# A change to a kernel

A Trainium2 kernel in Tile for eight cores. Each change is traced through the code before it is run; then its result is given, and at the end why.

## The kernel

This version passes the check below. Parts that the changes do not touch are left out, as marked.

~~~python
from concourse import mybir
import concourse.bass as bass
BF = mybir.dt.bfloat16
F32 = mybir.dt.float32
# ... lines 5 to 10 stand in the diff
LNEXP = "natural_log_exp_and_others"
GELU = "gelu_and_others"
def input_shard_spec():
    r = ("core_a", "core_b", "hbm")
    return {
        "x": (r, None, None, None),
        "L0_ffn_Wg": (r, None, None),
        "L0_ffn_Wu": (r, None, None),
        "L0_ffn_Wd": (r, None, None),
    }
# ... lines 21 to 27 stand in the diff
        h = ins[n]
        return h[tuple(slice(None) for _ in h.shape)]
    def t(shape, dt, name):
        return sb.tile(shape, dt, name=name)
    cnt = [0]
    def pm(name, tag="m", bufs=4):
        cnt[0] += 1
        return ps.tile([128, 512], F32, name=f"{name}{cnt[0]}", tag=tag, bufs=bufs)
    def ptw():
        cnt[0] += 1
        return ps.tile([128, 1024], BF, name=f"tw{cnt[0]}", tag="tw", bufs=1)
    def pw():
        cnt[0] += 1
        return ps.tile([128, 1024], BF, name=f"w{cnt[0]}", tag="w", bufs=1)
    def px(name):
        cnt[0] += 1
        return ps.tile([128, 1024], F32, name=f"{name}{cnt[0]}", tag="x", bufs=1)
    def mm(out, lhsT, rhs, start, stop):
        return T.matmul(out, lhsT=lhsT, rhs=rhs, start=start, stop=stop, skip_group_check=True)
    def act(out, in_, func, **kw):
        return A.activation(out=out, in_=in_, func=func, **kw)
# ... lines 49 to 59 stand in the diff
    psel = t([96, 6, 2, 32], BF, "psel")
    G.memset(psel[:], 0.0)
# ... lines 62 to 78 stand in the diff
        nc.sync.dma_start(out=qkvn[:, i], in_=ap(f"L0_attn_{n}_w").rearrange("(h d) k -> d h k", h=2))
        G.dma_start(out=bqkv[0:1, i * 256:i * 256 + 256], in_=ap(f"L0_attn_{n}_b").unsqueeze(0))
    on = t([128, 2, 256], BF, "on")
    nc.sync.dma_start(out=on[:], in_=ap("L0_attn_o_w").rearrange("(h d) k -> d h k", h=2))
    ob = t([1, 256], BF, "ob")
    G.dma_start(out=ob[:], in_=ap("L0_attn_o_b").unsqueeze(0))
    fcn = t([128, 8, 256], BF, "fcn")
    nc.sync.dma_start(out=fcn[:], in_=ap("L0_attn_fc_w").rearrange("(c d) k -> d c k", d=128))
    fcb = t([1, 1024], BF, "fcb")
    G.dma_start(out=fcb[:], in_=ap("L0_attn_fc_b").unsqueeze(0))
    pjn = t([128, 2, 1024], BF, "pjn")
    nc.sync.dma_start(out=pjn[:], in_=ap("L0_attn_proj_w").rearrange("(h d) k -> d h k", h=2))
    pjb = t([1, 256], BF, "pjb")
# ... lines 92 to 99 stand in the diff
    Sdn = t([128, 2, 512], BF, "Sdn")
    for e in range(2):
        nc.sync.dma_start(out=Wgn[:, e], in_=ap("L0_ffn_Wg")[e].rearrange("(c d) k -> d c k", d=128))
        nc.sync.dma_start(out=Wun[:, e], in_=ap("L0_ffn_Wu")[e].rearrange("(c d) k -> d c k", d=128))
    nc.sync.dma_start(out=Sgn[:], in_=ap("L0_ffn_Sg").rearrange("(c d) k -> d c k", d=128))
    nc.sync.dma_start(out=Sun[:], in_=ap("L0_ffn_Su").rearrange("(c d) k -> d c k", d=128))
# ... lines 106 to 200 stand in the diff
            d = dst[:, kh, 0:148]
            if wi is None:
                evac(kh, d, s)
            elif kh == 0:
                V.tensor_scalar(out=d, in0=s, scalar1=lnT[:, wi:wi + 1], scalar2=lnT[:, wi + 2:wi + 3], op0=ALU.mult, op1=ALU.add)
            else:
# ... lines 207 to 218 stand in the diff
        for j in range(4):
            mm(zB[32 * j:32 * j + 32, :], xnT[:, kh, 128:160], wqkv[:, kh, 256:768], False, kh == 1)
    for kh in range(2):
        mm(zV[:, 0:256], xnT[:, kh, 0:128], wqkv[:, kh, 512:768], False, kh == 1)
    for j in range(4):
        mm(zV[32 * j:32 * j + 32, 256:320], ones1[:, 128:160], bqkv[:, 64 * j:64 * j + 64], True, False)
# ... lines 225 to 276 stand in the diff
        T.transpose(pt[:, kh * 128:kh * 128 + 128], atA[:, kh * 128:kh * 128 + 128], idt[:])
    T.transpose(pt[0:64, 256:384], atB[:], idt[:])
# ... lines 279 to 359 stand in the diff
        k = cc.remote_dma_broadcast_einops(hna[0:74, 0:8, :], hn[:, 0, :], remote_sem=s, repeat="R p f -> S p R f")
        k = cc.remote_dma_broadcast_einops(hna[74:128, 0:8, :], hn[0:54, 1, :], remote_sem=s, repeat="R p f -> S p R f")
# ... lines 362 to 368 stand in the diff
            mm(lg[:, g], hnT[:, kh, g * 74:g * 74 + 74], gaT[:, kh], kh == 0, kh == 1)
    nmx = t([74, 2], F32, "nmx")
    V.tensor_reduce(out=nmx[:], in_=lg, axis=AX, op=ALU.max, negate=True)
    ex = t([74, 2, 16], F32, "ex")
    sm = t([74, 2], F32, "sm")
    for g in range(2):
        act(ex[:, g], lg[:, g], AF.Exp, bias=nmx[:, g:g + 1], accum_out=sm[:, g:g + 1])
    V.reciprocal(out=sm[:], in_=sm[:])
    wt = t([74, 2, 8, 2, 2], BF, "wt")
    smb = sm[:].unsqueeze(2).to_broadcast([74, 2, 16])
    wf = t([74, 2, 16], F32, "wf")
    V.tensor_tensor(out=wf[:], in0=ex[:], in1=smb, op=ALU.mult)
    hi = wt[:, :, :, 0, :]
    V.tensor_copy(out=hi, in_=wf[:].rearrange("p g (s e) -> p g s e", e=2))
    V.tensor_tensor(out=wt[:, :, :, 1, :], in0=wf[:].rearrange("p g (s e) -> p g s e", e=2), in1=hi, op=ALU.subtract)
    pt = ptw()
    for g in range(2):
        T.transpose(pt[0:32, g * 74:g * 74 + 74], wt[:, g].rearrange("p s t e -> p (s t e)"), idt[0:74, 0:74])
    wT = t([32, 148], BF, "wT")
    V.tensor_copy(out=wT[:], in_=pt[0:32, 0:148])
    key = t([4, 8, 148], BF, "key")
    with tc.collective(replica_groups=ALL, shared_outs=[key[:]], sems=1) as cc:
# ... lines 391 to 401 stand in the diff
        G.affine_select(out=sel[:], in_=sel[:], pattern=[[-1, 2], [0, 64]], compare_op=ALU.not_equal, fill=1.0, base=b, channel_multiplier=1)
    blk = t([128, 128], BF, "blk")
    G.memset(blk[:], 0.0)
    G.memset(blk[0:64, 0:64], 1.0)
    G.memset(blk[64:128, 64:128], 1.0)
    ji = t([128, 1], I32, "ji")
    G.iota(ji[0:64], pattern=[[0, 1]], base=0, channel_multiplier=1)
    G.iota(ji[64:128], pattern=[[0, 1]], base=0, channel_multiplier=1)
    jf = t([128, 1], F32, "jf")
    V.tensor_copy(out=jf[:], in_=ji[:])
# ... lines 412 to 414 left out
    V.tensor_scalar(out=ti[:], in0=ji[:], scalar1=24, scalar2=1 << 23, op0=ALU.logical_shift_left, op1=ALU.bitwise_or)
    V.tensor_scalar(out=th0[:], in0=ti[:].bitcast(F32), scalar1=1.0, scalar2=None, op0=ALU.mult)
    nz = t([128, 1], F32, "nz")
    V.tensor_scalar(out=nz[:], in0=jf[:], scalar1=0.5, scalar2=None, op0=ALU.is_gt)
    V.tensor_tensor(out=th0[:], in0=th0[:], in1=nz[:], op=ALU.mult)
    n1 = t([128, 1], F32, "n1")
    V.tensor_scalar(out=n1[:], in0=jf[:], scalar1=1.5, scalar2=-0.25, op0=ALU.is_gt, op1=ALU.mult)
    V.tensor_scalar(out=n1[:], in0=n1[:], scalar1=1.0, scalar2=None, op0=ALU.add)
    V.tensor_tensor(out=de[:], in0=th0[:], in1=n1[:], op=ALU.mult)
    dB = t([128, 4, 128], BF, "dB")
    V.tensor_scalar(out=dB[:, 0], in0=blk[:], scalar1=de[:], scalar2=None, op0=ALU.mult)
    W2 = t([128, 4, 2], BF, "W2")
    for i in range(1, 4):
        V.tensor_scalar(out=dB[:, i], in0=blk[:], scalar1=3.0 / 64 ** i, scalar2=None, op0=ALU.mult)
    for i in range(4):
        V.tensor_copy(out=W2[:, i], in_=dB[:, i, 0:128:64])
    cj = t([128, 4], F32, "cj")
    base = 1.0
    cfin = 1.0 - sum(3.0 / 64 ** i for i in range(1, 4))
    for i in range(1, 4):
        V.tensor_scalar(out=cj[:, i:i + 1], in0=jf[:], scalar1=3.0 / 64 ** i, scalar2=1.0 - sum(3.0 / 64 ** q for q in range(1, i)), op0=ALU.mult, op1=ALU.add)
    id4 = idt[0:4, 0:4]
# ... lines 437 to 440 left out
    G.affine_select(out=tri[:], in_=tri[:], pattern=[[1, 128]], compare_op=ALU.is_ge, fill=0.0, base=0, channel_multiplier=-1)
    ioi = t([128, 148], I32, "ioi")
    G.iota(ioi[:], pattern=[[1, 148]], base=1, channel_multiplier=0)
    iob = t([128, 148], BF, "iob")
    G.tensor_copy(out=iob[:], in_=ioi[:])
    selc = t([18, 9, 2, 64], BF, "selc")
    G.memset(selc[:], 0.0)
    G.affine_select(out=selc[:].rearrange("p c e j -> p (c e) j"), in_=selc[:].rearrange("p c e j -> p (c e) j"), pattern=[[-1, 18], [0, 64]], compare_op=ALU.not_equal, fill=1.0, base=0, channel_multiplier=1)
    selq = t([4, 2, 64], BF, "selq")
    G.memset(selq[:], 0.0)
    for b in (0, -2):
        G.affine_select(out=selq[:, :, 21], in_=selq[:, :, 21], pattern=[[-1, 2]], compare_op=ALU.not_equal, fill=1.0, base=b, channel_multiplier=1)
    is1 = t([128, 1], F32, "is1")
    G.memset(is1[0:64], 0.0)
    G.memset(is1[64:128], 1.0)
# ... lines 456 to 461 stand in the diff
    mm(Lb[:, 512:640], sel[:], key[:, :, 128:144], True, True)
    mm(Lb[:, 640:672], sel[:], key[:, :, 144:148], True, True)
    klo = t([4, 8, 16], BF, "klo")
    G.tensor_copy(out=klo[:], in_=key[:, :, 128:144])
    kt = pm("kt")
    kv = kt[:, 0:36].rearrange("p (c q) -> p c q", q=4)
    for c in range(9):
        lhs = key[:, c, 0:128] if c < 8 else klo[:].rearrange("p r i -> p (r i)")
        mm(kv[:, c], lhs, id4, True, True)
    ktb = t([128, 9, 4], BF, "ktb")
    A.copy(out=ktb[:], in_=kv)
    ktf = t([128, 9, 2], F32, "ktf")
    G.tensor_tensor(out=ktf[:], in0=ktb[:, :, 0:2], in1=ktb[:, :, 2:4], op=ALU.add)
    ND = 512
    KP = 148.0 - (1184 - ND) / 2.0
    junk1 = t([128, ND], BF, "junk1")
    junk2 = t([128, 1184 - ND], BF, "junk2")
# ... lines 479 to 481 left out
    sp = pm("sp")
    tcur = th0
    for it in range(4):
        cd = t([128, 1], F32, f"cd{it}")
        ca = t([128, 1], F32, f"ca{it}")
        V.tensor_scalar(out=junk1[:], in0=La[:], scalar1=tcur[:], scalar2=KP, op0=ALU.is_ge, op1=ALU.subtract, accum_out=cd[:])
        ic = act(junk2[:], Lb[:, 0:672], AF.Sign, scale=-1.0, bias=tcur[:], accum_out=ca[:])
        V.scalar_tensor_tensor(out=msk[:, it:it + 1], in0=ca[:], scalar=-0.5, in1=cd[:], op0=ALU.mult, op1=ALU.is_ge)
        if it == 0:
            mm(sp[:, 0:1], dB[:, 0], msk[:, 0:1], True, True)
            V.tensor_copy(out=lo[:], in_=sp[:, 0:1])
            mm(sp[:, 8:10], msk[:, 0:1].to_broadcast([128, 128]), W2[:, 0], True, True)
            V.tensor_copy(out=lo2[:], in_=sp[:, 8:10])
        elif it < 3:
# ... lines 496 to 501 stand in the diff
            else:
                V.tensor_scalar(out=tn[:], in0=sp[:, it:it + 1], scalar1=cj[:, it + 1:it + 2], scalar2=lo[:], op0=ALU.add, op1=ALU.mult)
# ... lines 504 to 510 stand in the diff
    G.memset(mk[:, 9], 0.0)
    V.tensor_tensor(out=mk[:, 0:9], in0=ktf[:], in1=thr[:].unsqueeze(1).to_broadcast([128, 9, 2]), op=ALU.is_ge)
    pin = pm("pin")
    pv = pin[:, 0:20].rearrange("p (c e) -> p c e", e=2)
    mm(pin[:, 0:20], tri[:], mk[:].rearrange("p c e -> p (c e)"), True, False)
    for s_ in range(1, 10):
        mm(pv[:, s_:10], onesb[:], mk[:, 0:10 - s_], False, s_ == 9)
    pos = t([128, 18], BF, "pos")
    V.tensor_tensor(out=pos[:], in0=pin[:, 0:18], in1=mk[:, 0:9].rearrange("p c e -> p (c e)"), op=ALU.mult)
    posd = t([128, 18, 2], BF, "posd")
# ... lines 521 to 546 stand in the diff
        o = pra[:, c * 128:c * 128 + 128] if c < 4 else prb[:, (c - 4) * 128:(c - 4) * 128 + 128]
        mm(o, selc[:, c].rearrange("p e j -> p (e j)"), posT[:], True, True)
    A.copy(out=posr[:, 0:512], in_=pra[:])
    A.copy(out=posr[:, 512:1152], in_=prb[:, 0:640])
    nt = t([128, 1], F32, "nt")
    G.tensor_tensor(out=nt[:], in0=ncl[:, 1:2], in1=ncl[:, 0:1], op=ALU.subtract)
    G.tensor_tensor(out=nt[:], in0=nt[:], in1=is1[:], op=ALU.mult)
# ... lines 554 to 562 stand in the diff
            n = (c1 - c0) * 150
            zg, zu = pm("zg"), pm("zu")
            for z, w in ((zg, WgT), (zu, WuT)):
                for c in range(c0, c1):
                    for kh in range(2):
                        mm(z[:, (c - c0) * 150:(c - c0) * 150 + 150], w[:, e, c, kh], xg[:, kh, e], kh == 0, kh == 1)
            gl = sb.tile([128, 450], BF, name=f"gl{e}{c0}", tag="gl", bufs=3)
            act(gl[:, 0:n], zg[:, 0:n], AF.Gelu)
            V.tensor_tensor(out=hT[:, e, c0:c1].rearrange("p c n -> p (c n)"), in0=gl[:, 0:n], in1=zu[:, 0:n], op=ALU.mult)
    wsp = pm("wsp")
    for q, (j0, m) in enumerate(((0, 64), (64, 64), (128, 20))):
        for e in range(2):
            o = wsp[64 * e:64 * e + m, 2 * q:2 * q + 2]
            if q == 2:
                mm(wsp[64 * e:64 * e + 64, 4:5], selq[:, e], key[:, 0, 144:145], True, False)
                mm(wsp[64 * e:64 * e + 64, 5:6], onesb[0:1, 0:64], idt[0:1, 1:2], False, False)
            for c in range(9):
                mm(o, oh[:, 2 * c + e, j0:j0 + m], ktb[:, c, e:4:2], c == 0 and q < 2, c == 8)
    ws = t([128, 3, 2], F32, "ws")
    V.tensor_copy(out=ws[:].rearrange("p a b -> p (a b)"), in_=wsp[:, 0:6])
    wsel = t([128, 3], F32, "wsel")
    V.tensor_tensor(out=wsel[:], in0=ws[:, :, 0], in1=ws[:, :, 1], op=ALU.add)
    eo = t([128, 3, 256], BF, "eo")
    G.memset(eo[:, 2], 0.0)
    for q, (j0, m) in enumerate(((0, 64), (64, 64), (128, 22))):
        eop = pm("eop")
        for c in range(8):
            for e in range(2):
                mm(eop[64 * e:64 * e + m, 0:256], hT[:, e, c, j0:j0 + m], WdT[:, e, c], c == 0, c == 7)
        if q < 2:
            V.tensor_scalar(out=eo[:, q], in0=eop[:, 0:256], scalar1=wsel[:, q:q + 1], scalar2=None, op0=ALU.mult)
        else:
            for e in range(2):
                V.tensor_scalar(out=eo[64 * e:64 * e + m, q], in0=eop[64 * e:64 * e + m, 0:256], scalar1=wsel[64 * e:64 * e + m, q:q + 1], scalar2=None, op0=ALU.mult)
    part = t([128, 10, 256], BF, "part")
    for c in range(0, 10, 2):
        sc = pm("sc")
        for b in range(2):
            n = 128 if c + b < 9 else 32
            for q in range(3) if c + b < 9 else (2,):
                mm(sc[0:n, b * 256:b * 256 + 256], ohT[:, q, (c + b) * 128:(c + b) * 128 + n], eo[:, q], q == 0 or c + b == 9, q == 2)
        if c < 8:
            evac(c // 2, part[:, c:c + 2].rearrange("p c d -> p (c d)"), sc[:])
        else:
            V.tensor_copy(out=part[:, 8], in_=sc[:, 0:256])
            A.copy(out=part[0:32, 9], in_=sc[0:32, 256:512])
    RA = t([128, 8, 256], BF, "RA")
    RB = t([20, 8, 256], BF, "RB")
    with tc.collective(replica_groups=ALL, shared_outs=[RA[:], RB[:]], sems=1) as cc:
        (s,) = cc.sems
        cc.remote_dma_broadcast_einops(RA[:], part[:, 0:8, :], remote_sem=s, rearrange="R p S f -> S p R f")
        cc.remote_dma_broadcast_einops(RB[0:16], part[:, 8, :], remote_sem=s, rearrange="R (S p) f -> S p R f")
        cc.remote_dma_broadcast_einops(RB[16:20], part[0:32, 9, :], remote_sem=s, rearrange="R (S p) f -> S p R f")
        cc.wait_inc(s, 48, acquire=[RA[:], RB[:]])
    hsT = t([128, 4, 148], BF, "hsT")
    for c0, c1 in ((0, 2), (2, 4)):
        n = (c1 - c0) * 148
        zg, zu = pm("sg"), pm("su")
        for z, w in ((zg, SgT), (zu, SuT)):
            for c in range(c0, c1):
                for kh in range(2):
                    mm(z[:, (c - c0) * 148:(c - c0) * 148 + 148], w[:, c, kh], hnT[:, kh], kh == 0, kh == 1)
        gs = sb.tile([128, 450], BF, name=f"gs{c0}", tag="gl", bufs=3)
        act(gs[:, 0:n], zg[:, 0:n], AF.Gelu)
        V.tensor_tensor(out=hsT[:, c0:c1].rearrange("p c n -> p (c n)"), in0=gs[:, 0:n], in1=zu[:, 0:n], op=ALU.mult)
    shf = t([74, 128], BF, "shf")
    G.memset(shf[:], 0.0)
    G.affine_select(out=shf[:], in_=shf[:], pattern=[[-1, 128]], compare_op=ALU.not_equal, fill=1.0, base=74, channel_multiplier=1)
    fpA, fpB = pm("fpA"), pm("fpB")
    mm(fpA[:, 0:256], idt[0:74, :], h1b[:, 0], True, False)
    mm(fpA[:, 0:256], shf[:], h1b[:, 1], False, False)
    for c in range(4):
        mm(fpA[:, 0:256], hsT[:, c, 0:128], SdT[:, c], False, False)
    mm(fpB[0:20, 0:256], idt[0:74, 54:74], h1b[:, 1], True, False)
    for c in range(4):
        mm(fpB[0:20, 0:256], hsT[:, c, 128:148], SdT[:, c], False, False)
    FA = t([128, 256], BF, "FA")
    FB = t([20, 256], BF, "FB")
    for r in range(8):
        mm(fpA[:, 0:256], idt[:], RA[:, r], False, r == 7)
    V.tensor_copy(out=FA[:], in_=fpA[:, 0:256])
    for r in range(8):
        mm(fpB[0:20, 0:256], idt[0:20, 0:20], RB[:, r], False, r == 7)
    A.copy(out=FB[:], in_=fpB[0:20, 0:256])
    OA = t([128, 8, 256], BF, "OA")
    OB = t([20, 8, 256], BF, "OB")
    with tc.collective(replica_groups=ALL, shared_outs=[OA[:], OB[:]], sems=1) as cc:
        (s,) = cc.sems
        cc.remote_dma_broadcast_einops(OA[:], FA[:], remote_sem=s, repeat="R p f -> S p R f")
        cc.remote_dma_broadcast_einops(OB[:], FB[:], remote_sem=s, repeat="R p f -> S p R f")
        cc.wait_inc(s, 32, acquire=[OA[:], OB[:]])
    o = outs[0][:, :, :].rearrange("(r b) n d -> b n r d", b=4)
    for b in range(3):
        (nc.sync if b != 1 else A).dma_start(out=o[b, 1:37], in_=OA[36 * b:36 * b + 36])
    nc.sync.dma_start(out=o[3, 1:21], in_=OA[108:128])
    A.dma_start(out=o[3, 21:37], in_=OB[0:16])
    A.dma_start(out=o[:, 0], in_=OB[16:20])
~~~

## The check

Each version is built for the chip and then run in the instruction-level simulator with its race detector on. The run must end, and the outputs must be finite and agree with the reference within bounds. A version can fail by a data race, a semaphore race, a deadlock, NaN or inf, wrong values, a read of memory that it has not written, or a refusal by the build. The simulator fills memory that was never written with NaN and refuses most reads of bytes that still belong to an earlier tile. Tile gives a tile its slot at its first write; tiles of one tag take their slots in the order in which the code first writes them, while other ready work may be reordered; a deadlock over slots is found when the kernel is built. The race detector takes semaphore waits and drains, with what follows from them, as order. Queue order serves between TensorE's matmuls and transposes, except in the row-tile case below; on another engine it does not order a compute instruction's write after an earlier compute instruction's read, whatever the distance. It also counts as data races, when nothing orders them, two engines on one PSUM bank and 32-partition quadrant, reads included; two matmuls from different row tiles of one tiling mode into one bank and quadrant; and two Pool instructions in which different Q7 cores both read or both write the same 16 partitions, the cores being counted from each operand's start partition. A wait on an engine's compute instruction covers its earlier compute instructions. Most reads of SBUF or PSUM bytes last written under another tensor's name are refused, padding included.

## Change 1, to the kernel above

~~~diff
--- before.py
+++ after.py
@@ -5,6 +5,7 @@
 I32 = mybir.dt.int32
 ALU = mybir.AluOpType
 AF = mybir.ActivationFunctionType
+ET = mybir.EngineType
 AX = mybir.AxisListType.X
 EPS = 1e-5
 ALL = [list(range(8))]
@@ -21,7 +22,8 @@
 def kernel(tc, ins, outs):
     nc = tc.nc
     with tc.sbuf_pool(name="sb", bufs=1) as sb, tc.psum_pool(name="ps", bufs=1) as ps:
-        body(tc, nc, sb, ps, ins, outs)
+        with tc.manual_schedule(engines={ET.PE, ET.Activation, ET.DVE}):
+            body(tc, nc, sb, ps, ins, outs)
 def body(tc, nc, sb, ps, ins, outs):
     V, A, G, T = nc.vector, nc.scalar, nc.gpsimd, nc.tensor
     def ap(n):
@@ -49,11 +51,11 @@
     A.preload_act_table_set(LNEXP)
     wz = t([128, 512], BF, "wz")
     V.memset(wz[:], 0.0)
-    def warm(n, after=None):
-        d = pm("warm")
+    def warm(n, tag="tw"):
+        cnt[0] += 1
+        d = ps.tile([128, 512], F32, name=f"warm{cnt[0]}", tag=tag, bufs=1)
         for _ in range(n):
             mm(d[:], wz[:, 0:128], wz[:], True, True)
-    warm(8)
     idt = t([128, 128], BF, "idt")
     G.memset(idt[:], 0.0)
     G.affine_select(out=idt[:], in_=idt[:], pattern=[[-1, 128]], compare_op=ALU.not_equal, fill=1.0, base=0, channel_multiplier=1)
@@ -62,17 +64,30 @@
     for half in range(2):
         v = psel[:, :, half, half:32:2]
         G.affine_select(out=v, in_=v, pattern=[[-16, 6], [-1, 16]], compare_op=ALU.not_equal, fill=1.0, base=0, channel_multiplier=1)
+    Pm = t([39, 148], BF, "Pm")
+    G.memset(Pm[:], 0.0)
+    G.affine_select(out=Pm[:, 0:144], in_=Pm[:, 0:144], pattern=[[0, 4], [-1, 36]], compare_op=ALU.not_equal, fill=1.0, base=-1, channel_multiplier=1)
+    G.affine_select(out=Pm[:, 0:144], in_=Pm[:, 0:144], pattern=[[0, 144]], compare_op=ALU.not_equal, fill=1.0, base=-37, channel_multiplier=1)
+    G.affine_select(out=Pm[:, 144:148], in_=Pm[:, 144:148], pattern=[[0, 4]], compare_op=ALU.not_equal, fill=1.0, base=0, channel_multiplier=1)
+    G.affine_select(out=Pm[:, 144:148], in_=Pm[:, 144:148], pattern=[[0, 4]], compare_op=ALU.not_equal, fill=1.0, base=-38, channel_multiplier=1)
+    ones1 = t([1, 160], BF, "ones1")
+    V.memset(ones1[:], 1.0)
+    epst = t([128, 2], F32, "epst")
+    V.memset(epst[:, 0:1], EPS)
+    V.memset(epst[:, 1:2], EPS * EPS)
+    def nat(name):
+        return sb.tile([128, 4096], BF, name=name, tag=name[:3], bufs=1)
     xr = t([96, 12, 96], BF, "xr")
     nc.sync.dma_start(out=xr[:], in_=ap("x").rearrange("b c h w -> h (b c) w"))
     Wn = t([128, 2, 768], BF, "Wn")
-    A.dma_start(out=Wn[:], in_=ap("L0_tok_W").rearrange("(h d) k -> d h k", h=2))
+    nc.sync.dma_start(out=Wn[:], in_=ap("L0_tok_W").rearrange("(h d) k -> d h k", h=2))
     posb = t([39, 256], BF, "posb")
     A.dma_start(out=posb[0:37, :], in_=ap("L0_tok_pos_embedding")[0])
     A.dma_start(out=posb[37:38, :], in_=ap("L0_tok_b").unsqueeze(0))
     A.dma_start(out=posb[38:39, :], in_=ap("L0_tok_class_token")[0])
     lnv = t([8, 128], BF, "lnv")
     for i, n in enumerate(["ln1_w", "ln1_b", "ln2_w", "ln2_b"]):
-        nc.sync.dma_start(out=lnv[2 * i:2 * i + 2, :], in_=ap("L0_attn_" + n).rearrange("(h d) -> h d", h=2))
+        G.dma_start(out=lnv[2 * i:2 * i + 2, :], in_=ap("L0_attn_" + n).rearrange("(h d) -> h d", h=2))
     qkvn = t([128, 3, 2, 256], BF, "qkvn")
     bqkv = t([1, 768], BF, "bqkv")
     for i, n in enumerate("qkv"):
@@ -92,8 +107,9 @@
     G.dma_start(out=pjb[:], in_=ap("L0_attn_proj_b").unsqueeze(0))
     gan = t([16, 256], BF, "gan")
     G.dma_start(out=gan[:], in_=ap("L0_ffn_gate_w"))
-    Wgn = t([128, 2, 8, 256], BF, "Wgn")
-    Wun = t([128, 2, 8, 256], BF, "Wun")
+    Wgt, Wut = nat("Wgn"), nat("Wun")
+    Wgn = Wgt[:].rearrange("p (e c k) -> p e c k", e=2, c=8)
+    Wun = Wut[:].rearrange("p (e c k) -> p e c k", e=2, c=8)
     Wdn = t([128, 2, 2, 1024], BF, "Wdn")
     Sgn = t([128, 4, 256], BF, "Sgn")
     Sun = t([128, 4, 256], BF, "Sun")
@@ -106,95 +122,114 @@
     nc.sync.dma_start(out=Sdn[:], in_=ap("L0_ffn_Sd").rearrange("(h d) k -> d h k", h=2))
     for e in range(2):
         nc.sync.dma_start(out=Wdn[:, e], in_=ap("L0_ffn_Wd")[e].rearrange("(h d) k -> d h k", h=2))
-    Pm = t([39, 148], BF, "Pm")
-    G.memset(Pm[:], 0.0)
-    G.affine_select(out=Pm[:, 0:144], in_=Pm[:, 0:144], pattern=[[0, 4], [-1, 36]], compare_op=ALU.not_equal, fill=1.0, base=-1, channel_multiplier=1)
-    G.affine_select(out=Pm[:, 0:144], in_=Pm[:, 0:144], pattern=[[0, 144]], compare_op=ALU.not_equal, fill=1.0, base=-37, channel_multiplier=1)
-    G.affine_select(out=Pm[:, 144:148], in_=Pm[:, 144:148], pattern=[[0, 4]], compare_op=ALU.not_equal, fill=1.0, base=0, channel_multiplier=1)
-    G.affine_select(out=Pm[:, 144:148], in_=Pm[:, 144:148], pattern=[[0, 4]], compare_op=ALU.not_equal, fill=1.0, base=-38, channel_multiplier=1)
-    ones1 = t([1, 160], BF, "ones1")
-    V.memset(ones1[:], 1.0)
-    epst = t([128, 1], F32, "epst")
-    V.memset(epst[:], EPS)
+    units = []
     def evac(i, out, in_):
         if i % 2 == 0:
             V.tensor_copy(out=out, in_=in_)
         else:
             A.copy(out=out, in_=in_)
-    ev = [0]
-    def prep(dst, blocks, eng=None):
+    def queue(dst, blocks):
         for k in range(0, len(blocks), 8):
-            pt = pw()
-            b = blocks[k:k + 8]
-            for j, src in enumerate(b):
-                T.transpose(pt[:, j * 128:j * 128 + 128], src, idt[:])
-            n = 128 * len(b)
-            if eng is None:
-                evac(ev[0], dst[:, k * 128:k * 128 + n], pt[:, 0:n])
-                ev[0] += 1
-            else:
-                evac(eng, dst[:, k * 128:k * 128 + n], pt[:, 0:n])
+            units.append((dst[:, k * 128:(k + len(blocks[k:k + 8])) * 128], blocks[k:k + 8]))
+    def bg(eng, tag="w"):
+        dst, blocks = units.pop(0)
+        pt = pw() if tag == "w" else ptw()
+        for j, src in enumerate(blocks):
+            T.transpose(pt[:, j * 128:j * 128 + 128], src, idt[:])
+        evac(eng, dst, pt[:, 0:128 * len(blocks)])
+    woT = t([128, 2, 256], BF, "woT")
+    fcT = t([128, 8, 2, 128], BF, "fcT")
+    pjT = t([128, 8, 256], BF, "pjT")
+    WgT = t([128, 2, 8, 2, 128], BF, "WgT")
+    WuT = t([128, 2, 8, 2, 128], BF, "WuT")
+    WdT = t([128, 2, 8, 256], BF, "WdT")
+    SgT = t([128, 4, 2, 128], BF, "SgT")
+    SuT = t([128, 4, 2, 128], BF, "SuT")
+    SdT = t([128, 4, 256], BF, "SdT")
+    queue(woT[:].rearrange("p k n -> p (k n)"), [on[:, dh, kh * 128:kh * 128 + 128] for kh in range(2) for dh in range(2)])
+    queue(fcT[:].rearrange("p c k n -> p (c k n)"), [fcn[:, c, kh * 128:kh * 128 + 128] for c in range(8) for kh in range(2)])
+    queue(pjT[:].rearrange("p c d -> p (c d)"), [pjn[:, dh, c * 128:c * 128 + 128] for c in range(8) for dh in range(2)])
+    for e in range(2):
+        for dst, src in ((WgT, Wgn), (WuT, Wun)):
+            queue(dst[:, e].rearrange("p c k n -> p (c k n)"), [src[:, e, c, kh * 128:kh * 128 + 128] for c in range(8) for kh in range(2)])
+    queue(SgT[:].rearrange("p c k n -> p (c k n)"), [Sgn[:, c, kh * 128:kh * 128 + 128] for c in range(4) for kh in range(2)])
+    queue(SuT[:].rearrange("p c k n -> p (c k n)"), [Sun[:, c, kh * 128:kh * 128 + 128] for c in range(4) for kh in range(2)])
+    queue(SdT[:].rearrange("p c d -> p (c d)"), [Sdn[:, dh, c * 128:c * 128 + 128] for c in range(4) for dh in range(2)])
+    for e in range(2):
+        queue(WdT[:, e].rearrange("p c d -> p (c d)"), [Wdn[:, e, dh, c * 128:c * 128 + 128] for c in range(8) for dh in range(2)])
+    warm(8)
     xs = t([96, 8, 148], BF, "xs")
-    xps = [pm("xp") for _ in range(3)]
+    Wr = t([128, 2, 8, 96], BF, "Wr")
+    xpx = px("xpx")
+    xps = [pm("xp")[0:96, 0:192] for _ in range(4)] + [xpx[0:96, 0:192], xpx[0:96, 512:704]]
+    xsv = xs[:, :, 0:144].rearrange("p q (b gh g) -> p gh b g q", b=4, gh=6)
     for gh in range(6):
-        xp = xps[gh // 2][0:96, (gh % 2) * 192:(gh % 2) * 192 + 192]
         for half in range(2):
             for c in range(3):
-                mm(xp[32 * c:32 * c + 32, :].rearrange("p (b g q) -> p b g q", b=4, g=6), psel[:, gh, half], xr[:].rearrange("h (b c) (g hf q) -> h c hf b g q", c=3, hf=2, q=8)[:, c, half], half == 0, half == 1)
-        evac(gh, xs[:, :, 0:144].rearrange("p q (b gh g) -> p gh b g q", b=4, gh=6)[:, gh], xp.rearrange("p (b g q) -> p b g q", b=4, g=6))
+                mm(xps[gh][32 * c:32 * c + 32, :].rearrange("p (b g q) -> p b g q", b=4, g=6), psel[:, gh, half],
+                   xr[:].rearrange("h (b c) (g hf q) -> h c hf b g q", c=3, hf=2, q=8)[:, c, half], half == 0, half == 1)
+        evac(gh, xsv[:, gh], xps[gh].rearrange("p (b g q) -> p b g q", b=4, g=6))
+    V.tensor_copy(out=Wr[:, 0], in_=Wn[:, 0].rearrange("d (p q) -> d q p", q=8))
+    A.copy(out=Wr[:, 1], in_=Wn[:, 1].rearrange("d (p q) -> d q p", q=8))
     WT = t([96, 8, 256], BF, "WT")
-    for k in range(2):
-        pt = pw() if k == 0 else ptw()
-        for j in range(8):
-            q, h = k * 4 + j // 2, j % 2
-            src = Wn[:, h].rearrange("d (p q) -> d p q", q=8)[:, :, q]
-            T.transpose(pt[0:96, j * 128:(j + 1) * 128], src, idt[:])
-        evac(k, WT[:, k * 4:k * 4 + 4].rearrange("p q d -> p (q d)"), pt[0:96, :])
-    h0p = pm("h0")[0:74].rearrange("p (g d) -> p g d", g=2)
-    for g in range(2):
+    wts = [pw(), ptw()] + [ps.tile([128, 1024], BF, name=f"wt{i}", tag="m", bufs=4) for i in range(2)]
+    for k in range(4):
+        for j in range(4):
+            q, h = k * 2 + j // 2, j % 2
+            T.transpose(wts[k][0:96, j * 128:(j + 1) * 128], Wr[:, h, q], idt[:])
+        evac(k, WT[:, k * 2:k * 2 + 2].rearrange("p q d -> p (q d)"), wts[k][0:96, 0:512])
+    h0x = px("h0x")
+    h0p = h0x[0:74].rearrange("p (g d) -> p g d", g=2)[:, :, 0:256]
+    for g in range(2):
+        mm(h0p[:, g], Pm[:, g * 74:g * 74 + 74], posb[:], True, False)
         n = 74 if g == 0 else 70
-        mm(h0p[:, g], Pm[:, g * 74:g * 74 + 74], posb[:], True, False)
         for q in range(8):
-            lhs = xs[:, q, g * 74:g * 74 + n]
-            mm(h0p[0:n, g], lhs, WT[:, q], False, q == 7)
-    def ln(src, w2, name):
+            mm(h0p[0:n, g], xs[:, q, g * 74:g * 74 + n], WT[:, q], False, q == 7)
+    wqkv = t([128, 2, 768], BF, "wqkv")
+    wtl = []
+    for i in range(3):
+        pt = (pw, ptw, pw)[i]()
+        wtl.append(pt)
+        for kh in range(2):
+            for dh in range(2):
+                T.transpose(pt[:, kh * 256 + dh * 128:kh * 256 + dh * 128 + 128], qkvn[:, i, dh, kh * 128:kh * 128 + 128], idt[:])
+        if i < 2:
+            A.copy(out=wqkv[:, :, i * 256:i * 256 + 256], in_=pt[:, 0:512].rearrange("p (k d) -> p k d", k=2))
+    zA, zV, zB = pm("zA"), pm("zV"), pm("zB")
+    mm(zA[:], ones1[:, 0:128], bqkv[:, 0:512], True, False)
+    for j in range(4):
+        mm(zB[32 * j:32 * j + 32, :], ones1[:, 128:160], bqkv[:, 256:768], True, False)
+    mm(zV[:, 0:256], ones1[:, 0:128], bqkv[:, 512:768], True, False)
+    def stats(src, name):
         st = t([74, 2, 6], F32, name + "st")
         mv = t([74, 2, 2], F32, name + "mv")
-        for g in range(2):
-            V.bn_stats(out=st[:, g], in_=src[:, g])
-            V.bn_aggr(out=mv[:, g], in_=st[:, g])
-        return mv
-    mv = ln(h0p, None, "l1")
-    vv = t([74, 2, 2], F32, "vv")
-    V.tensor_scalar(out=vv[:, :, 0], in0=mv[:, :, 1], scalar1=1.0 + EPS, scalar2=EPS * EPS + EPS * 0.0, op0=ALU.mult, op1=ALU.add)
-    V.tensor_scalar(out=vv[:, :, 1], in0=mv[:, :, 1], scalar1=EPS, scalar2=None, op0=ALU.add)
-    rr = t([74, 2, 2], F32, "rr")
-    lv = t([74, 2, 2], F32, "lv")
-    act(lv[:], vv[:], AF.Ln)
-    act(rr[:], lv[:], AF.Exp, scale=-0.5)
+        return st, mv
+    def stat(src, st, mv, g):
+        V.bn_stats(out=st[:, g], in_=src[:, g])
+        V.bn_aggr(out=mv[:, g], in_=st[:, g])
+    lt = t([74, 2], F32, "lt")
+    def rstd(mv, r, g, scale=1.0, bias=0):
+        act(lt[:, g:g + 1], mv[:, g, 1:2], AF.Ln, scale=scale, bias=epst[0:74, bias:bias + 1])
+        return act(r[:, g:g + 1], lt[:, g:g + 1], AF.Exp, scale=-0.5)
+    st1, mv1 = stats(h0p, "l1")
+    r1, r1x = t([74, 2], F32, "r1"), t([74, 2], F32, "r1x")
     xn = t([74, 2, 256], BF, "xn")
-    for g in range(2):
-        V.tensor_scalar(out=xn[:, g], in0=h0p[:, g], scalar1=mv[:, g, 0:1], scalar2=rr[:, g, 0:1], op0=ALU.subtract, op1=ALU.mult)
     h0 = t([74, 2, 256], F32, "h0")
-    A.copy(out=h0[:], in_=h0p)
     x1 = t([74, 2, 256], F32, "x1")
     for g in range(2):
-        G.tensor_scalar(out=x1[:, g], in0=h0[:, g], scalar1=mv[:, g, 0:1], scalar2=rr[:, g, 1:2], op0=ALU.subtract, op1=ALU.mult)
+        stat(h0p, st1, mv1, g)
+        rstd(mv1, r1, g, 1.0 + EPS, 1)
+    for g in range(2):
+        V.tensor_scalar(out=xn[:, g], in0=h0p[:, g], scalar1=mv1[:, g, 0:1], scalar2=r1[:, g:g + 1], op0=ALU.subtract, op1=ALU.mult)
+    A.copy(out=wqkv[:, :, 512:768], in_=wtl[2][:, 0:512].rearrange("p (k d) -> p k d", k=2))
     lnT = t([128, 8], F32, "lnT")
     pt = ptw()
     T.transpose(pt[:, 0:8], lnv[:], idt[0:8, 0:8])
     V.tensor_copy(out=lnT[:], in_=pt[:, 0:8])
-    wqkv = t([128, 2, 768], BF, "wqkv")
-    for i in range(3):
+    def featmajor(src, dst, wi):
         pt = ptw()
-        for kh in range(2):
-            for dh in range(2):
-                T.transpose(pt[:, kh * 256 + dh * 128:kh * 256 + dh * 128 + 128], qkvn[:, i, dh, kh * 128:kh * 128 + 128], idt[:])
-        evac(i, wqkv[:, :, i * 256:i * 256 + 256], pt[:, 0:512].rearrange("p (k d) -> p k d", k=2))
-    def featmajor(src, dst, wi, width):
-        pt = ptw()
-        for kh in range(2):
-            for g in range(2):
+        for g in range(2):
+            for kh in range(2):
                 T.transpose(pt[:, kh * 148 + g * 74:kh * 148 + g * 74 + 74], src[:, g, kh * 128:kh * 128 + 128], idt[0:74, 0:74])
         for kh in range(2):
             s = pt[:, kh * 148:kh * 148 + 148]
@@ -207,12 +242,12 @@
                 act(d, s, AF.Identity, scale=lnT[:, wi + 1:wi + 2], bias=lnT[:, wi + 3:wi + 4])
     xnT = t([128, 2, 160], BF, "xnT")
     G.memset(xnT[:, :, 148:160], 0.0)
-    featmajor(xn, xnT, 0, 148)
-    zA, zV, zB = pm("zA"), pm("zV"), pm("zB")
-    mm(zA[:], ones1[:, 0:128], bqkv[:, 0:512], True, False)
-    for j in range(4):
-        mm(zB[32 * j:32 * j + 32, :], ones1[:, 128:160], bqkv[:, 256:768], True, False)
-    mm(zV[:, 0:256], ones1[:, 0:128], bqkv[:, 512:768], True, False)
+    featmajor(xn, xnT, 0)
+    for g in range(2):
+        rstd(mv1, r1x, g)
+    A.copy(out=h0[:], in_=h0p)
+    for g in range(2):
+        G.tensor_scalar(out=x1[:, g], in0=h0[:, g], scalar1=mv1[:, g, 0:1], scalar2=r1x[:, g:g + 1], op0=ALU.subtract, op1=ALU.mult)
     for kh in range(2):
         mm(zA[:], xnT[:, kh, 0:128], wqkv[:, kh, 0:512], False, kh == 1)
     for kh in range(2):
@@ -225,52 +260,84 @@
     for kh in range(2):
         for j in range(4):
             mm(zV[32 * j:32 * j + 32, 256:320], xnT[:, kh, 128:160], wqkv[:, kh, 64 * j:64 * j + 64], False, kh == 1)
-    def phi(z, n, name):
+    def phi_exp(z, n, name):
         e = t([128, n], BF, name + "e")
         act(e[:], z, AF.Exp)
+        return e
+    def phi(z, e, n, name):
         V.tensor_scalar(out=e[:], in0=e[:], scalar1=1.0, scalar2=None, op0=ALU.min)
         r = t([128, n], BF, name)
         V.scalar_tensor_tensor(out=r[:], in0=z, scalar=1.0, in1=e[:], op0=ALU.add, op1=ALU.max)
         return r
-    qkA = phi(zA[:], 512, "qkA")
-    kB = phi(zB[:, 0:256], 256, "kB")
-    qB = phi(zV[:, 256:320], 64, "qB")
     vA = t([128, 17, 16], BF, "vA")
     vB = t([128, 17, 16], BF, "vB")
     G.memset(vA[:, 16, :], 1.0)
     G.memset(vB[:, 16, :], 1.0)
+    eA = phi_exp(zA[:], 512, "qkA")
+    ekB = phi_exp(zB[:, 0:256], 256, "kB")
+    eqB = phi_exp(zV[:, 256:320], 64, "qB")
     A.copy(out=vA[:, 0:16, :], in_=zV[:, 0:256].rearrange("p (h e) -> p e h", h=16))
     A.copy(out=vB[:, 0:16, :], in_=zB[:, 256:512].rearrange("p (h e) -> p e h", h=16))
+    qkA = phi(zA[:], eA, 512, "qkA")
+    kB = phi(zB[:, 0:256], ekB, 256, "kB")
+    qB = phi(zV[:, 256:320], eqB, 64, "qB")
     jobs = [(qkA[:, 64 * c:64 * c + 64], qkA[:, 256:512], vA, V) for c in range(4)]
     jobs.append((qB[:], kB[:], vB, G))
-    order = (4, 0, 1, 2, 3)
-    prods = [None] * 5
-    for n in order:
+    prs, p2s, Sbs = [], [], []
+    def prod1(n):
         q, k, v, E = jobs[n]
-        pr = sb.tile([128, 4, 16, 16], BF, name=f"pr{n}", tag="pr", bufs=3)
+        pr = sb.tile([128, 4, 16, 16], BF, name=f"pr{n}", tag="pr", bufs=5)
         E.tensor_tensor(out=pr[:], in0=q.rearrange("p (h d) -> p h d", h=4).unsqueeze(2).to_broadcast([128, 4, 16, 16]),
                         in1=k.rearrange("p (h d) -> p h d", h=16).unsqueeze(1).to_broadcast([128, 4, 16, 16]), op=ALU.mult)
-        S = pm("S")
+        prs.append(pr)
+    def sum1(n, S):
         for d in range(16):
-            mm(S[:, 0:64], idt[:], pr[:].rearrange("p h g d -> p (h g) d")[:, :, d], d == 0, d == 15)
+            mm(S, idt[:], prs[n][:].rearrange("p h g d -> p (h g) d")[:, :, d], d == 0, d == 15)
         Sb = t([128, 4, 16], BF, f"Sb{n}")
-        A.copy(out=Sb[:].rearrange("p h g -> p (h g)"), in_=S[:, 0:64])
-        prods[n] = Sb
+        A.copy(out=Sb[:].rearrange("p h g -> p (h g)"), in_=S)
+        Sbs.append(Sb)
+    def prod2(n):
+        q, k, v, E = jobs[n]
+        p2 = sb.tile([128, 4, 17, 16], BF, name=f"p2{n}", tag="p2", bufs=5)
+        E.tensor_tensor(out=p2[:], in0=Sbs[n][:].unsqueeze(2).to_broadcast([128, 4, 17, 16]),
+                        in1=v[:].unsqueeze(1).to_broadcast([128, 4, 17, 16]), op=ALU.mult)
+        p2s.append(p2)
     atA = t([128, 256], BF, "atA")
     atB = t([128, 64], BF, "atB")
-    for n in (0, 1, 2, 4, 3):
-        q, k, v, E = jobs[n]
-        p2 = sb.tile([128, 4, 17, 16], BF, name=f"p2{n}", tag="p2", bufs=3)
-        E.tensor_tensor(out=p2[:], in0=prods[n][:].unsqueeze(2).to_broadcast([128, 4, 17, 16]),
-                        in1=v[:].unsqueeze(1).to_broadcast([128, 4, 17, 16]), op=ALU.mult)
+    NDs = []
+    def sum2(n):
         ND = pm("ND")
+        NDs.append(ND)
         for d in range(16):
-            mm(ND[:, 0:68], idt[:], p2[:].rearrange("p h e g -> p (h e) g")[:, :, d], d == 0, d == 15)
-        ndv = ND[:, 0:68].rearrange("p (h e) -> p h e", e=17)
+            mm(ND[:, 0:68], idt[:], p2s[n][:].rearrange("p h e g -> p (h e) g")[:, :, d], d == 0, d == 15)
+    def norm(n):
+        ndv = NDs[n][:, 0:68].rearrange("p (h e) -> p h e", e=17)
         rc = t([128, 4], F32, f"rc{n}")
         V.reciprocal(out=rc[:], in_=ndv[:, :, 16])
         at = atA[:, 64 * n:64 * n + 64] if n < 4 else atB[:]
         V.tensor_tensor(out=at.rearrange("p (h e) -> p h e", e=16), in0=ndv[:, :, 0:16], in1=rc[:].unsqueeze(2).to_broadcast([128, 4, 16]), op=ALU.mult)
+    for n in range(5):
+        prod1(n)
+    Sx = px("Sx")
+    sum1(0, Sx[:, 0:64])
+    bg(1)
+    sum1(1, Sx[:, 512:576])
+    bg(1)
+    sum1(2, pm("S")[:, 0:64])
+    sum1(3, pm("S")[:, 0:64])
+    prod2(0)
+    prod2(1)
+    bg(1)
+    sum1(4, pm("S")[:, 0:64])
+    prod2(2)
+    prod2(3)
+    prod2(4)
+    for n in range(5):
+        if n < 4:
+            bg(1)
+        sum2(n)
+        norm(n)
+    bg(1)
     aT = t([128, 2, 148], BF, "aT")
     pt = ptw()
     for kh in range(2):
@@ -279,81 +346,70 @@
     T.transpose(pt[64:128, 256:384], atB[:], idt[:])
     V.tensor_copy(out=aT[:, :, 0:128], in_=pt[:, 0:256].rearrange("p (k n) -> p k n", k=2))
     bv = pt[:, 256:384].rearrange("p (a b n) -> p a b n", a=2, b=2)
-    A.copy(out=aT[0:64, :, 128:148], in_=bv[0:64, :, 0, 0:20])
-    A.copy(out=aT[64:128, :, 128:148], in_=bv[64:128, :, 1, 0:20])
-    woT = t([128, 2, 256], BF, "woT")
-    pt = ptw()
-    for kh in range(2):
-        for dh in range(2):
-            T.transpose(pt[:, kh * 256 + dh * 128:kh * 256 + dh * 128 + 128], on[:, dh, kh * 128:kh * 128 + 128], idt[:])
-    A.copy(out=woT[:], in_=pt[:, 0:512].rearrange("p (k d) -> p k d", k=2))
-    fcT = t([128, 2, 1024], BF, "fcT")
-    prep(fcT[:].rearrange("p k n -> p (k n)"), [fcn[:, c, kh * 128:kh * 128 + 128] for kh in range(2) for c in range(8)], 1)
+    V.tensor_copy(out=aT[0:64, :, 128:148], in_=bv[0:64, :, 0, 0:20])
+    V.tensor_copy(out=aT[64:128, :, 128:148], in_=bv[64:128, :, 1, 0:20])
+    opx = px("opx")
+    op = opx[0:74].rearrange("p (g d) -> p g d", g=2)[:, :, 0:256]
+    x2 = t([74, 2, 256], F32, "x2")
+    st2, mv2 = stats(x2, "l2")
+    r2 = t([74, 2], F32, "r2")
+    xn2 = t([74, 2, 256], BF, "xn2")
+    for g in range(2):
+        mm(op[:, g], ones1[:, 0:74], ob[:], True, False)
+        for kh in range(2):
+            mm(op[:, g], aT[:, kh, g * 74:g * 74 + 74], woT[:, kh], False, kh == 1)
+    z = [pm("z") for _ in range(3)]
+    zg_ = ((0, 3), (3, 6), (6, 8))
+    for g in range(2):
+        V.tensor_tensor(out=x2[:, g], in0=x1[:, g], in1=op[:, g], op=ALU.add)
+        stat(x2, st2, mv2, g)
+        i2 = rstd(mv2, r2, g)
+    A.preload_act_table_set(GELU)
+    bg(1)
+    for g in range(2):
+        V.tensor_scalar(out=xn2[:, g], in0=x2[:, g], scalar1=mv2[:, g, 0:1], scalar2=r2[:, g:g + 1], op0=ALU.subtract, op1=ALU.mult)
+    hx = t([74, 2, 256], F32, "hx")
+    G.tensor_tensor(out=hx[:], in0=h0[:], in1=x2[:], op=ALU.add)
     gaT = t([128, 2, 16], BF, "gaT")
     pt = ptw()
     for kh in range(2):
         T.transpose(pt[:, kh * 16:kh * 16 + 16], gan[:, kh * 128:kh * 128 + 128], idt[0:16, 0:16])
     V.tensor_copy(out=gaT[:].rearrange("p k e -> p (k e)"), in_=pt[:, 0:32])
-    pjT = t([128, 8, 256], BF, "pjT")
-    prep(pjT[:].rearrange("p c d -> p (c d)"), [pjn[:, dh, c * 128:c * 128 + 128] for c in range(8) for dh in range(2)], 1)
-    WgT = t([128, 2, 8, 2, 128], BF, "WgT")
-    WuT = t([128, 2, 8, 2, 128], BF, "WuT")
-    WdT = t([128, 2, 8, 256], BF, "WdT")
-    SgT = t([128, 4, 2, 128], BF, "SgT")
-    SuT = t([128, 4, 2, 128], BF, "SuT")
-    SdT = t([128, 4, 256], BF, "SdT")
-    for e in range(2):
-        prep(WgT[:, e].rearrange("p c k n -> p (c k n)"), [Wgn[:, e, c, kh * 128:kh * 128 + 128] for c in range(8) for kh in range(2)], 1)
-        prep(WuT[:, e].rearrange("p c k n -> p (c k n)"), [Wun[:, e, c, kh * 128:kh * 128 + 128] for c in range(8) for kh in range(2)], 1)
-    op = pm("op")[0:74].rearrange("p (g d) -> p g d", g=2)
-    x2 = t([74, 2, 256], F32, "x2")
-    for g in range(2):
-        mm(op[:, g], ones1[:, 0:74], ob[:], True, False)
-        for kh in range(2):
-            mm(op[:, g], aT[:, kh, g * 74:g * 74 + 74], woT[:, kh], False, kh == 1)
-        V.tensor_tensor(out=x2[:, g], in0=x1[:, g], in1=op[:, g], op=ALU.add)
-    hx = t([74, 2, 256], F32, "hx")
-    G.tensor_tensor(out=hx[:], in0=h0[:], in1=x2[:], op=ALU.add)
-    def rstd(mv, name):
-        l = t([74, 2], F32, name + "l")
-        r = t([74, 2], F32, name + "r")
-        act(l[:], mv[:, :, 1], AF.Ln, bias=epst[0:74])
-        return r, act(r[:], l[:], AF.Exp, scale=-0.5)
-    def preload(table, after):
-        with tc.issue_after(after.ins):
-            A.preload_act_table_set(table)
-    mv2 = ln(x2, None, "l2")
-    r2, i2 = rstd(mv2, "l2")
-    preload(GELU, i2)
-    xn2 = t([74, 2, 256], BF, "xn2")
-    for g in range(2):
-        V.tensor_scalar(out=xn2[:, g], in0=x2[:, g], scalar1=mv2[:, g, 0:1], scalar2=r2[:, g:g + 1], op0=ALU.subtract, op1=ALU.mult)
+    warm(3)
     xn2T = t([128, 2, 148], BF, "xn2T")
-    featmajor(xn2, xn2T, 4, 148)
+    featmajor(xn2, xn2T, 4)
     gT = t([128, 8, 148], BF, "gT")
-    for c0, c1 in ((0, 3), (3, 6), (6, 8)):
-        z = pm("z")
+    for i, (c0, c1) in enumerate(zg_):
         for c in range(c0, c1):
-            o = z[:, (c - c0) * 148:(c - c0) * 148 + 148]
+            o = z[i][:, (c - c0) * 148:(c - c0) * 148 + 148]
             mm(o, fcb[:, c * 128:c * 128 + 128], ones1[:, 0:148], True, False)
             for kh in range(2):
-                mm(o, fcT[:, kh, c * 128:c * 128 + 128], xn2T[:, kh], False, kh == 1)
-        ig = act(gT[:, c0:c1].rearrange("p c n -> p (c n)"), z[:, 0:(c1 - c0) * 148], AF.Gelu)
-    preload(LNEXP, ig)
-    pp = pm("pp")[0:74].rearrange("p (g d) -> p g d", g=2)
+                mm(o, fcT[:, c, kh], xn2T[:, kh], False, kh == 1)
+        act(gT[:, c0:c1].rearrange("p c n -> p (c n)"), z[i][:, 0:(c1 - c0) * 148], AF.Gelu)
+    A.preload_act_table_set(LNEXP)
+    bg(0)
+    ppx = px("ppx")
+    pp = ppx[0:74].rearrange("p (g d) -> p g d", g=2)[:, :, 0:256]
+    for g in range(2):
+        mm(pp[:, g], ones1[:, 0:74], pjb[:], True, False)
+    for cs in ((0, 1, 2), (3, 4, 5), (6, 7)):
+        for g in range(2):
+            for c in cs:
+                mm(pp[:, g], gT[:, c, g * 74:g * 74 + 74], pjT[:, c], False, c == 7)
     h1 = t([74, 2, 256], F32, "h1")
     h1b = t([74, 2, 256], BF, "h1b")
-    for g in range(2):
-        mm(pp[:, g], ones1[:, 0:74], pjb[:], True, False)
-        for c in range(8):
-            mm(pp[:, g], gT[:, c, g * 74:g * 74 + 74], pjT[:, c], False, c == 7)
+    st3, mv3 = stats(h1, "l3")
+    r3 = t([74, 2], F32, "r3")
+    hn = t([74, 2, 256], BF, "hn")
+    for g in range(2):
         V.tensor_tensor(out=h1[:, g], in0=hx[:, g], in1=pp[:, g], op=ALU.add)
+        stat(h1, st3, mv3, g)
+        rstd(mv3, r3, g)
+    bg(1)
     G.tensor_copy(out=h1b[:], in_=h1[:])
-    mv3 = ln(h1, None, "l3")
-    r3, _ = rstd(mv3, "l3")
-    hn = t([74, 2, 256], BF, "hn")
     for g in range(2):
         V.tensor_scalar(out=hn[:, g], in0=h1[:, g], scalar1=mv3[:, g, 0:1], scalar2=r3[:, g:g + 1], op0=ALU.subtract, op1=ALU.mult)
+    warm(3)
     hna = t([128, 9, 256], BF, "hna")
     with tc.collective(replica_groups=ALL, shared_outs=[hna[:]], sems=1) as cc:
         (s,) = cc.sems
@@ -362,7 +418,7 @@
         k = cc.remote_dma_broadcast_einops(hna[:, 8, :], hn[54:70, 1, :], remote_sem=s, repeat="R p f -> S (R p) f")
         cc.wait_inc(s, 48, acquire=[hna[:]])
     hnT = t([128, 2, 148], BF, "hnT")
-    featmajor(hn, hnT, None, 148)
+    featmajor(hn, hnT, None)
     lg = pm("lg")[0:74, 0:32].rearrange("p (g e) -> p g e", g=2)
     for g in range(2):
         for kh in range(2):
@@ -391,11 +447,6 @@
         (s,) = cc.sems
         cc.remote_dma_broadcast_einops(key[:], wT[:], remote_sem=s, rearrange="R (S q) n -> S q R n")
         cc.wait_inc(s, 16, acquire=[key[:]])
-    for e in range(2):
-        prep(WdT[:, e].rearrange("p c d -> p (c d)"), [Wdn[:, e, dh, c * 128:c * 128 + 128] for c in range(8) for dh in range(2)])
-    prep(SgT[:].rearrange("p c k n -> p (c k n)"), [Sgn[:, c, kh * 128:kh * 128 + 128] for c in range(4) for kh in range(2)])
-    prep(SuT[:].rearrange("p c k n -> p (c k n)"), [Sun[:, c, kh * 128:kh * 128 + 128] for c in range(4) for kh in range(2)])
-    prep(SdT[:].rearrange("p c d -> p (c d)"), [Sdn[:, dh, c * 128:c * 128 + 128] for c in range(4) for dh in range(2)])
     sel = t([4, 128], BF, "sel")
     G.memset(sel[:], 0.0)
     for b in (0, -2):
@@ -456,6 +507,10 @@
     jp = t([128, 3], F32, "jp")
     for q in range(3):
         V.tensor_scalar(out=jp[:, q:q + 1], in0=jf[:], scalar1=float(64 * q + 1), scalar2=None, op0=ALU.add)
+    bg(1)
+    bg(0, "tw")
+    bg(1)
+    bg(0, "tw")
     La, Lb = pm("La"), px("Lb")
     mm(La[:], sel[:], key[:, 0:4, 0:128], True, True)
     mm(Lb[:, 0:512], sel[:], key[:, 4:8, 0:128], True, True)
@@ -496,6 +551,9 @@
             for i in range(1, it + 1):
                 mm(sp[:, it:it + 1], dB[:, i], msk[:, i:i + 1], i == 1, i == it)
         if it < 3:
+            if units:
+                bg(1)
+            warm(2)
             tn = t([128, 1], F32, f"tn{it}")
             if it == 0:
                 V.tensor_tensor(out=tn[:], in0=cj[:, 1:2], in1=lo[:], op=ALU.mult)
@@ -504,7 +562,7 @@
             tcur = tn
     for i in range(1, 4):
         mm(sp[:, 10:12], msk[:, i:i + 1].to_broadcast([128, 128]), W2[:, i], i == 1, i == 3)
-    preload(GELU, ic)
+    A.preload_act_table_set(GELU)
     thr = t([128, 2], F32, "thr")
     V.scalar_tensor_tensor(out=thr[:], in0=sp[:, 10:12], scalar=cfin, in1=lo2[:], op0=ALU.add, op1=ALU.mult)
     mk = t([128, 10, 2], BF, "mk")
@@ -521,26 +579,16 @@
     V.tensor_copy(out=posd[:], in_=pos[:].unsqueeze(2).to_broadcast([128, 18, 2]))
     ncl = t([128, 2], F32, "ncl")
     V.tensor_copy(out=ncl[:], in_=pin[:, 18:20])
-    oh = t([128, 18, 148], BF, "oh")
+    pt = ptw()
+    T.transpose(pt[0:18, 0:128], pos[:], idt[:])
+    posT = t([18, 128], BF, "posT")
+    V.tensor_copy(out=posT[:], in_=pt[0:18, 0:128])
+    oh = nat("Wgn_oh")[:, 0:2664].rearrange("p (c j) -> p c j", c=18)
     for c0, c1 in ((0, 4), (4, 8), (8, 13), (13, 18)):
         n = c1 - c0
         V.tensor_tensor(out=oh[:, c0:c1].rearrange("p c (a b) -> p c a b", b=2),
                         in0=iob[:].rearrange("p (a b) -> p a b", b=2).unsqueeze(1).to_broadcast([128, n, 74, 2]),
                         in1=posd[:, c0:c1].unsqueeze(2).to_broadcast([128, n, 74, 2]), op=ALU.is_equal)
-    xg = t([128, 2, 2, 150], BF, "xg")
-    G.memset(xg[:, :, :, 148], 0.0)
-    for e in range(2):
-        G.tensor_copy(out=xg[:, :, e, 149], in_=hnT[:, :, 144])
-    ga = [pm("ga"), pm("ga")]
-    for c in range(9):
-        for kh in range(2):
-            mm(ga[kh][:, 0:296], hna[:, c, kh * 128:kh * 128 + 128], oh[:, 2 * c:2 * c + 2].rearrange("p e j -> p (e j)"), c == 0, c == 8)
-    V.tensor_copy(out=xg[:, 0, :, 0:148], in_=ga[0][:, 0:296].rearrange("p (e j) -> p e j", e=2))
-    A.copy(out=xg[:, 1, :, 0:148], in_=ga[1][:, 0:296].rearrange("p (e j) -> p e j", e=2))
-    pt = ptw()
-    T.transpose(pt[0:18, 0:128], pos[:], idt[:])
-    posT = t([18, 128], BF, "posT")
-    V.tensor_copy(out=posT[:], in_=pt[0:18, 0:128])
     pra, prb = pm("pra"), px("prb")
     posr = t([128, 1184], BF, "posr")
     for c in range(9):
@@ -554,9 +602,20 @@
     G.tensor_tensor(out=nt[:], in0=nt[:], in1=ncl[:, 0:1], op=ALU.add)
     G.tensor_scalar(out=nt[:], in0=nt[:], scalar1=-1.0, scalar2=148.0, op0=ALU.mult, op1=ALU.add)
     V.tensor_scalar(out=posr[:, 1152:1184], in0=iob[:, 0:32], scalar1=nt[:], scalar2=150.0, op0=ALU.is_le, op1=ALU.mult)
-    ohT = t([128, 3, 1184], BF, "ohT")
-    for q in range(3):
+    ohT = nat("Wun_ohT")[:, 0:3552].rearrange("p (q n) -> p q n", q=3)
+    xg = t([128, 2, 2, 150], BF, "xg")
+    G.memset(xg[:, :, :, 148], 0.0)
+    for e in range(2):
+        G.tensor_copy(out=xg[:, :, e, 149], in_=hnT[:, :, 144])
+    ga = [pm("ga"), pm("ga")]
+    for c in range(9):
+        for kh in range(2):
+            mm(ga[kh][:, 0:296], hna[:, c, kh * 128:kh * 128 + 128], oh[:, 2 * c:2 * c + 2].rearrange("p e j -> p (e j)"), c == 0, c == 8)
+    for q in range(2):
         V.tensor_scalar(out=ohT[:, q], in0=posr[:], scalar1=jp[:, q:q + 1], scalar2=None, op0=ALU.is_equal)
+    V.tensor_copy(out=xg[:, 0, :, 0:148], in_=ga[0][:, 0:296].rearrange("p (e j) -> p e j", e=2))
+    A.copy(out=xg[:, 1, :, 0:148], in_=ga[1][:, 0:296].rearrange("p (e j) -> p e j", e=2))
+    V.tensor_scalar(out=ohT[:, 2], in0=posr[:], scalar1=jp[:, 2:3], scalar2=None, op0=ALU.is_equal)
     hT = t([128, 2, 8, 150], BF, "hT")
     for e in range(2):
         for c0, c1 in ((0, 3), (3, 6), (6, 8)):
~~~

### Trace

1. Diff, hunk by hunk.
 - `ET`, and `tc.manual_schedule` over PE, Activation and DVE: these three keep code order.
 - `warm` moves from tag "m" to "tw".
 - `Pm`, `ones1` and `epst` move up; `epst` gets two columns. `nat` makes [128,4096] BF tiles tagged by the first three letters of the name. `Wn` loads from sync, `lnv` from Pool.
 - `Wgn`/`Wun` become views of `nat` tiles.
 - `prep` becomes a list `units` with `queue` and `bg`. Patch embedding uses "m" and "x" tiles plus `Wr`; LN becomes `stats`/`stat`/`rstd` with a shared `lt`; `wqkv` is built earlier.
 - `featmajor` loses its width argument; `x1` moves; `phi` is split.
 - Attention becomes `prod1`/`sum1`/`prod2`/`sum2`/`norm`, with bufs 5 and `bg` calls between.
 - `op`, `pp` move to "x"; `fcT` is relaid as [c, k]; more `bg`, `warm(3)`.
 - The `prep` calls for `WdT`, `SgT`, `SuT`, `SdT` after the key exchange are removed. Four `bg` calls precede `La`.
 - `if units: bg(1)` and `warm(2)` in the bisection loop.
 - `oh`, `ohT` live in `nat` tiles; the gather moves later.

2. PSUM budget. "m" is 4 banks, "tw" 1, "w" 1, and "x" is 1024 F32, so 2 banks: 8 in all. The warm tile [128,512] F32 is 2 KiB, as is the [128,1024] BF tile. The Trainium skill's PSUM page gives 8 banks of 2 KiB, so the set fits exactly.

3. Patch embedding. `xps` holds four "m" tiles, then `xpx[0:96, 0:192]` and `[.., 512:704]`, one bank each. `wts[2]` and `wts[3]` take "m" slots freed by the evacuations of gh=0 and 1. For k=0: q=0,1; k=3: q=6,7; the write `WT[:, k * 2:k * 2 + 2]` covers 0 to 7. `h0x` takes "x" after gh=5 is evacuated. `xs` columns 144 to 147 stay unwritten, but g=1 uses n=70, so it reads 74 to 143 only. Nothing unwritten is touched here.

4. Does in-order PE wait on itself for `wqkv`? i=0 takes "w", i=1 "tw", i=2 "w" again after the ACT copy of i=0, which ACT reaches with no later PE result. The third copy comes after the `rstd` calls, which need only `h0p`. Between, PE asks only for "tw" (lnT), freed by the copy of i=1. No cycle forms.

5. LN constants. The old `vv[..,0]` was var*(1+EPS)+EPS². The new call `rstd(mv1, r1, g, 1.0 + EPS, 1)` uses scale 1+EPS and bias column 1, EPS*EPS. `r1x` uses column 0, EPS. The values agree. `lt` is rewritten by ACT after an ACT read; Tile tracks write-after-read on tiles and emits the waits.

6. Attention slots. zA, zB and zV hold three "m" slots, and `sum1(2)` takes the fourth. `sum1(3)` needs zA back: its readers are the ACT Exp and the DVE `phi`, both ahead of anything dependent on S. `Sx` waits for `h0x`, whose last readers `xn` and `h0` are earlier. The `pr` and `p2` tags have five slots for five tiles each. ND tiles free through `norm`, after `prod2(3)` on DVE, which needs only Sb0 to Sb3. The order completes.

7. Later slots. `opx` follows `Sx`, `ppx` follows `opx`, then `Lb`, then `prb`, each after its readers in code order. `La`, `kt`, `sp`, `pin` fill "m"; `kt` is freed by the copy into `ktb`, and `La` after it=3, leaving room for `pra`, `ga`, `ga`. No slot cycle is found.

8. Do the queued units all get run? Each `queue` call cuts its blocks by 8. woT 4 blocks: 1 unit (index 0). fcT 16: 2 (1, 2). pjT 16: 2 (3, 4). e=0: Wg 5, 6, Wu 7, 8; e=1: Wg 9, 10, Wu 11, 12. Sg 13, Su 14, Sd 15 (8 blocks each). Wd e=0: 16, 17. Wd e=1: 18, 19. Total 20.

9. The pops, in code order.
 - After `sum1(0)`, after `sum1(1)`, after `prod2(1)`: 3.
 - `if n < 4: bg(1)`: n=0 to 3, giving 7. One after the loop: 8.
 - After the GELU preload: 9. `bg(0)` after LNEXP: 10. After `rstd(mv3, ...)`: 11.
 - Four before `La`: 15.
 - `if it < 3: if units: bg(1)`: it=0, 1, 2, giving 18.
 
 No other call is in the diff, and unchanged left-out lines cannot call a function that the change introduces. Indices 18 and 19 stay in `units`.

10. Consequence. Indices 18, 19 are `WdT[:, e]` with e=1, both halves, columns 0 to 1023 of that expert. The old writer, `prep(WdT[:, e]...)` for both e, is removed. The reader remains: `mm(eop[64 * e:64 * e + m, 0:256], hT[:, e, c, j0:j0 + m], WdT[:, e, c], c == 0, c == 7)`. At q=0, c=0, e=1 it reads `WdT[:, 1, 0]`, which nothing wrote. `WdT` has its own name and one buffer, and its slot comes with the e=0 write, so the e=1 half is memory never written, holding NaN fill.

11. Reuse of `Wgn`/`Wun`. Wg's last unit (index 10) is pop 11, and Wu's last (12) is pop 13, both before `oh` and `ohT` are written. `oh` writes all 2664 columns it reads, `ohT` all 3552. This reuse holds.

12. Remaining places. `fcT[:, c, kh]` matches its block order c, kh. `Wgn[:, e, c, ...]` slices a view of matching shape. SBUF: pr and p2 grow by about 8.3 KiB, `Wr` by 3 KiB, while oh and ohT give back about 12.1 KiB; the total does not grow.

13. Weighing. No cycle, refusal or race was found ahead of the expert-1 down projection. The unwritten read is certain on every schedule because it comes from a count of Python calls. It would then spread NaN through `eo` and `part`, but the first event is the read itself. The forecast is a failure by a read of memory never written.

Verdict before the run: it reads memory that it has not written, or goes out of bounds (chance of passing: 4 in 100).

### Result

The version read memory that it had not written, or went out of bounds.

~~~text
concourse.bass_interp.WorkerFailure: Worker process crashed during simulation: 1 (exit code 1), 2 (exit code 1), 3 (exit code 1), 4 (exit code 1), 5 (exit code 1), 6 (exit code 1), 7 (exit code 1), 8 (exit code 1)
Worker 1 raised RuntimeError: Attempt to read data for sbuf tensor WdT_192 (id: 36) accessed memory that's uninitialized
(The other workers' errors are in this exception's `raised`, and on stderr.)
~~~

## Trying a fix

Steps 9 and 10 found this fault: the message names `WdT_192`, and the two units left at indices 18 and 19 are the expert-1 half of `WdT`. A repair can supply two more pops before `eop`; beside the four before `La` they follow the same pattern.

~~~diff
--- before.py
+++ after.py
@@ -508,4 +508,6 @@
     for q in range(3):
         V.tensor_scalar(out=jp[:, q:q + 1], in0=jf[:], scalar1=float(64 * q + 1), scalar2=None, op0=ALU.add)
+    bg(1)
+    bg(0, "tw")
     bg(1)
     bg(0, "tw")
~~~

Eleven pops, six before `La` and three in the bisection loop make 20, so every unit runs and both halves of `WdT` are written before `eop`. The added calls use tags "w" and "tw", whose tiles are freed by copies that need no later result, so no slot cycle should form. No SBUF or PSUM is added. The remaining risk is a fault hidden behind the read, such as wrong values or a race in the tail; the layouts checked agree. Chance of passing: 87 in 100.

The patched version passed the check.

The pass confirms that draining all 20 units supplies expert 1's weights within bounds; the patched version was not run on a chip. The patch cures the fault and keeps the change's queue. It gives up some spreading: two more units stand ahead of `La` in the code order of PE, Activation and DVE. `if units` skips no pop with the patch or without it, and an assertion that `units` is empty would guard the count.

## Why change 1 failed

The rule is the check's: a plain matmul's read of memory that no instruction has written is refused, and a transpose left in a Python list emits no instruction. Before the change the eager `prep(WdT[:, e]...)` calls emitted every block for both experts ahead of the reader, so no count of pops could matter.

A chip would be harmed, by the code: without those transposes expert 1's down projection multiplies by whatever SBUF holds. That is not run.

The trace in hindsight. The forecast was right. Steps 8 to 10 decided it.

Step 7 is false in its words "`La` after it=3, leaving room for `pra`, `ga`, `ga`". The "m" tiles run `lg`, `La`, `kt`, `sp`, `pin`, `pra`, `ga`, `ga`. The two slots it names as freed cannot hold three tiles; a third comes from `sp`, last read for `thr`, or from `pin`, last read for `ncl`, both before `pra`. The conclusion of no cycle survives that.

Step 10 is false in "columns 0 to 1023 of that expert": `WdT[:, e]` has 8 × 256 = 2048 columns, and units 18 and 19 cover 0 to 1023 and 1024 to 2047. Its point, that all of expert 1 is unwritten, stands.

Step 4 is false in "Between, PE asks only for "tw" (lnT)": the bias matmuls into `zA`, `zB` and `zV` stand between the transposes of i=2 and its copy, and take three "m" slots. Earlier evacuations free those, so no cycle forms there either.

The build reached simulation, which settles the PSUM fit of step 2 and the slot-cycle doubts of steps 4, 6 and 7 for this version, and the patched version passed with its two further pops.

To carry over. When eager preparation becomes a queue drained by scattered calls, count the queued units against the pops actually executed, loop guards included, and find which tensor's last units are never written.
